# A change to a kernel

A Trainium2 kernel in raw Bass. Each change is traced through the code before it is run; then its result is given, and at the end why.

## The inputs

From the reference program:

~~~python
kernel_name = 'mk_xattn_ffn_d1_seqx_r4_9196b7'
~~~

The reference program's inputs, by name, type and shape:

~~~text
x: float32 [4, 512, 512]
ctx_1024: float32 [4, 512, 256]
L0_xattn_in_proj_w: float32 [512, 256]
L0_xattn_conv_w: float32 [512, 1, 4]
L0_xattn_conv_b: float32 [512]
L0_xattn_x_proj_w: float32 [48, 512]
L0_xattn_dt_proj_w: float32 [512, 16]
L0_xattn_dt_proj_b: float32 [512]
L0_xattn_A_log: float32 [512, 16]
L0_xattn_D: float32 [512]
L0_ffn_gate_w: float32 [16, 512]
L0_ffn_w_gate_up: float32 [16, 512, 704]
L0_ffn_w_down: float32 [16, 352, 512]
L0_ffn_shared_gate_up: float32 [512, 1408]
L0_ffn_shared_down: float32 [704, 512]
~~~

## The kernel

This version passes the check below. Parts that the changes do not touch are left out, as marked.

~~~python
import concourse.bass as bass
from concourse import mybir
from contextlib import ExitStack
F32 = mybir.dt.float32
I32 = mybir.dt.int32
U32 = mybir.dt.uint32
F32R = mybir.dt.float32r
ALU = mybir.AluOpType
ACT = mybir.ActivationFunctionType
AX = mybir.AxisListType
P = 128
B, L = 4, 512
DM, H = 256, 512
DT, NE = H // P, 16
NS, RK = 16, 16
NX = RK + 1 + 2 * NS
I = 352
IT = [(0, 128), (128, 128), (256, 96)]
KH = H // P
T = B * L
NT = T // P
TB = L // P
# ... lines 23 to 25 left out
EPS = 1e-5
GRP = 4
# ... lines 28 to 41 stand in the diff
LATE_AT = (0, 0, 0, 0, 1, 2, 3, 4, 5, 6, 6, 6, 6, 6, 6, 6, 6)
XN_TURN_AT = (12, 9)
GATE_AT, HT_AT, XN_AT, XNT_AT = 9, 4, (14, 10), (15, 15)
TAKE_AT, LOGITS_AT, GATED_AT, HIDDEN_AT, STATS_AT, ADD_AT = 2, 5, 4, (12, 15), (8, 1), 15
def last_in_bank(k):
    if k >= RING_H:
        return k - RING_H
    return max(m for m in range(STEPS) if m % RING_H == k) - STEPS
def by_vector(n):
# ... lines 51 to 60 stand in the diff
    def batch_rows(t, b):
        return t[bass.ds(b * L, L), :].rearrange("(t p) h -> p t h", p=P)
    with ExitStack() as stack:
        def sb(name, shape, dt=F32):
            return stack.enter_context(nc.sbuf_tensor(name, shape, dt))
        def sem(name):
            return stack.enter_context(nc.semaphore(name))
        bank = [stack.enter_context(nc.psum_tensor(f"bank{i}", [P, 512], F32)) for i in range(8)]
        XIN, XDB, DTP = bank[0:2], bank[2], bank[4:8]
        SZT = ((bank[3], bank[3], bank[2], bank[3]), (bank[3], bank[2], bank[3], bank[2]))
        HS, Y, GU, YO, TP = bank[0:3], bank[3], bank[4:6], bank[6], bank[7]
        G, U = GU
# ... lines 73 to 83 left out
        c_alog = sb("c_alog", [P, DT, NS])
        c_a = sb("c_a", [P, DT, NS])
# ... lines 86 to 92 left out
        def psb(name, shape, dt=F32):
            return pre.enter_context(nc.sbuf_tensor(name, shape, dt))
# ... lines 95 to 108 stand in the diff
        p_mv = psb("p_mv", [P, TB, 2])
        p_ve = psb("p_ve", [P, TB])
        p_rs = psb("p_rs", [P, TB])
        p_ctx.append(psb("p_ctx1", [P, 2, L]))
        psb("p_gap", [P, 2888])
        p_x.append(psb("p_x1", [P, TB, H]))
        pre.close()
        scan = ExitStack()
        dbu = scan.enter_context(nc.sbuf_tensor("dbu", [P, NS, L], F32))
        gs = scan.enter_context(nc.sbuf_tensor("gs", [P, RING_G, L], F32))
# ... lines 119 to 127 left out
        sb("e_end", [P, (NS + RING_G) * L - 4 * 3 * H - 9 * H - 3 * P])
# ... lines 129 to 140 left out
        slots = ExitStack()
        def msb(name, shape, dt=F32):
# ... lines 143 to 154 stand in the diff
        raw.close()
        r_mx = sb("r_mx", [P, NT])
# ... lines 157 to 189 left out
        e_h = sb("e_h", [P, 3 * P])
        beyond = sb("beyond", [P, BEYOND])
# ... lines 192 to 197 stand in the diff
        o = K * NT * P
        r_rhs = flat[:, o:o + K * NT * 2 * UNITS].rearrange("p (c v u) -> p c v u", v=2, u=UNITS)
        r_ohq = gs[:, :, :].rearrange("p n l -> p (n l)")[:, 0:K * NT * UNITS].rearrange("p (c u) -> p c u", u=UNITS)
# ... lines 201 to 205 left out
        e_gu_lo = sb("e_gu_lo", [P, 2, KH, 2 * I], F32R)
        e_hT_hi = sb("e_hT_hi", [P, 3, P], F32R)
# ... lines 208 to 218 stand in the diff
            gu0_loaded gu1_loaded gate_split gu_split dn_loaded dn_split rounded_done lo_done xT_split e_taken hT_split gidx_ready w_copied
            gx0_loaded gx1_loaded ex_ready exT_copied eg_ready eu_ready esg_ready eh_ready ehT_ready ehT_copied
            ey_ready ey_taken scattered tstat_done route_step idx_step waits_passed""".split()
# ... lines 222 to 230 stand in the diff
        x_loaded = [s["x0_loaded"], s["x1_loaded"]]
# ... lines 232 to 243 stand in the diff
        rounded_done, lo_done, xT_split, eu_taken, hT_split = s["rounded_done"], s["lo_done"], s["xT_split"], s["e_taken"], s["hT_split"]
        gx_loaded = [s["gx0_loaded"], s["gx1_loaded"]]
        (gidx_ready, w_copied) = s["gidx_ready"], s["w_copied"]
        at = names.index("ex_ready")
        (ex_ready, exT_copied, eg_ready, eu_ready, esg_ready, eh_ready, ehT_ready, ehT_copied,
         ey_ready, ey_taken, scattered, tstat_done, route_step, idx_step, waits_passed) = [s[n] for n in names[at:at + 15]]
        block = stack.enter_context(nc.Block())
        def held(eng):
            eng.sem_inc(waits_passed)
        def from_one(eng, count):
            eng.sem_inc(count, 1)
        def wait(eng, sem_, count):
            if count > 0:
                eng.wait_ge(sem_, count)
        @block.sync
        def _(sp):
            for count in (out_stored, xn0_stored, xn1_stored):
                from_one(sp, count)
            def load_ctx(b):
                wait(sp, xin_ready, (b - 1) * DT)
                sp.dma_start(p_ctx[b % 2][:], ctxT[b:b + 1].rearrange("a (t p) l -> p (a t) l", p=P)).then_inc(ctx_loaded, 16)
            def load_x(b):
                wait(sp, z_turned, (b - 1) * TB)
                sp.dma_start(p_x[b % 2][:], batch_rows(x, b)).then_inc(z_loaded[b % 2], 16)
# ... lines 268 to 279 stand in the diff
            def load_bc(b, g, which):
                dst, row, done = ((Bs, 0, b_loaded), (Cs, NS, c_loaded))[which]
                src = bc_d[bass.ds(b, 1), row + g * GRP:row + (g + 1) * GRP, :].rearrange("a n l -> a (n l)")
                sp.dma_start(dst[:, g * GRP:(g + 1) * GRP, :].rearrange("p n l -> p (n l)"),
                             src.to_broadcast([P, GRP * L])).then_inc(done[g], 16)
# ... lines 285 to 290 stand in the diff
                sp.dma_start(m_x[:, par], batch_rows(x, b)[:, :, q * P:(q + 1) * P]).then_inc(x_loaded[par], 16)
                sp.dma_start(m_szT[:, par, :], sz_d[bass.ds(b, 1), :, q, :].rearrange("a p l -> p (a l)")).then_inc(s_loaded[par], 16)
# ... lines 293 to 298 left out
            for dst, src in ((p_xp[:, :, 0:RK], xp_rows[:, :, 0:RK]), (p_xp[:, :, RK + 1:NX], xp_rows[:, :, RK:RK + 2 * NS]),
# ... lines 300 to 311 left out
            sp.wait_ge(bc_stored, 16)
# ... lines 313 to 315 left out
            u_store(1)
            dt_store(0)
# ... lines 318 to 323 stand in the diff
            dt_store(1)
            bc_store(2)
# ... lines 326 to 331 stand in the diff
            dt_store(2)
            sz_store(3)
            u_store(3)
            sp.wait_ge(z_turned, B * TB)
            sp.wait_ge(sz_stored, 16)
# ... lines 337 to 343 stand in the diff
                for t, (r, n) in enumerate(IT):
                    sp.dma_start(ws_dn[0:n, c, t, :], sdn[c * I + r:c * I + r + n, :]).then_inc(weights_loaded, 16)
            def x1_store(b, q, i):
                sp.wait_ge(x1_ready, i + 1)
                held(sp)
                sp.dma_start(batch_rows(x1_d, b)[:, :, q * P:(q + 1) * P], m_x[:, q % 2]).then_inc(x1_stored, 16)
            def xt_load(j, jb):
                sp.wait_ge(x1_stored, jb * 16 * DT + 16 * DT)
                sp.dma_start(xt[:, j[1], :], x1_d[bass.ds(j[0] * P, P), :]).then_inc(xt_loaded[j[1]], 16)
            def xn_store(j):
                sp.wait_ge(xn_ready, j[0] + 1)
                sp.dma_start(xn_d[bass.ds(j[0] * P + SPARE, P), :], f_xn[:, j[1] % 2, :]).then_inc(xn_stored[j[1] % 2], 16)
            def out_store(f):
                sp.wait_ge(down_added, 1 + f[0] + 1)
                sp.dma_start(out[bass.ds(f[0] * P, P), :], xt[:, (f[1] + 2) % 4, :]).then_inc(out_stored, 16)
            def slot(b, q, rows, last=False):
                i = b * DT + q
                later = not (isinstance(b, int) and b == 0 and q == 0)
                more = later and not (last and q == DT - 1)
                nb, nq = (b, q + 1) if q < DT - 1 else (b + 1, 0)
                new_bc = q == DT - 1 and not last
# ... lines 365 to 371 stand in the diff
                if new_bc:
                    for g in range(NG):
                        sp.wait_ge(dbu_ready, i * NG + g + 1)
# ... lines 375 to 377 left out
                if more:
                    sp.wait_ge(x1_stored, i * 16)
                    held(sp)
                    load_xsz(nb, nq)
                if rows:
                    sp.wait_ge(out_stored, 1 + j[0] * 16)
                    held(sp)
# ... lines 385 to 387 left out
                        xt_load((j[0] + 1, q + 1), b - 1)
# ... lines 389 to 394 stand in the diff
                            out_store(j)
# ... lines 396 to 399 left out
            slot(0, 0, False)
# ... lines 401 to 410 stand in the diff
                for q in range(DT):
# ... lines 412 to 414 left out
            def load_gu(e, ring):
                sp.dma_start(e_gu[ring][:], wgu[bass.ds(e, 1)].rearrange("a (t p) n -> p (a t) n", p=P)).then_inc(gu_loaded[ring], 16)
            def load_dn(e):
                sp.dma_start(e_dn[:, 0:2, :], wdn[bass.ds(e, 1), 0:2 * P, :].rearrange("a (t p) n -> p (a t) n", p=P)).then_inc(dn_loaded, 16)
                sp.dma_start(e_dn[0:IT[2][1], 2, :], wdn[bass.ds(e, 1), 2 * P:I, :].rearrange("a p n -> (a p) n")).then_inc(dn_loaded, 16)
# ... lines 420 to 431 left out
            sp.wait_ge(ymm_done, B * STEPS)
# ... lines 433 to 446 left out
            sp.wait_ge(tables_ready, 1)
# ... lines 448 to 456 left out
        def _(pe):
            mm = nc.tensor.matmul
            for count in (xnT_ready, hT_ready, down_ready, eu_ready, ey_ready):
                from_one(pe, count)
            pe.wait_ge(in_loaded, 16)
            def x_in(b, q):
                if q == 0:
                    pe.wait_ge(ctx_loaded, b * 16 + 16)
                wait(pe, conv_done, b * DT + q - 1)
                for t in range(2):
                    last = mm(XIN[q % 2][:], p_in[:, t, q * P:(q + 1) * P], p_ctx[b % 2][:, t, :], start=t == 0, stop=t == 1)
                last.then_inc(xin_ready, 1)
            def z_turn(b, q):
                pe.wait_ge(z_norm, b * TB + q + 1)
                final = b == B - 1
                if q == 0:
                    wait(pe, sz_ready, b * TB)
# ... lines 474 to 480 left out
            def x_dbl(b):
# ... lines 482 to 488 stand in the diff
                wait(pe, dt_ready, (b - 1) * DT + q + 1)
                mm(DTP[q][:], p_dtw[:, q * P:(q + 1) * P], p_xd[0:RK + 1, :], start=True, stop=True).then_inc(dtp_ready, 1)
# ... lines 491 to 516 left out
            def add_turned(tile, first, final):
                for t in range(TB):
                    last = mm(Y[:, t * P:(t + 1) * P], tile[:, t * P:(t + 1) * P], ident[:], is_transpose=True,
                              start=first and t == 0, stop=final and t == TB - 1)
                return last
            def y_sum(b, q, m):
                i, n = b * DT + q, ORDER[m]
                if m == 0 and not (isinstance(i, int) and i < 1):
                    pe.wait_ge(y_taken, i)
                if m == SKIP_AT:
                    pe.wait_ge(du_ready, i + 1)
                    add_turned(m_du, False, False)
                if n in POOL_N:
                    pe.wait_ge(gp_ready, i * NP + by_pool(n) + 1)
# ... lines 531 to 537 stand in the diff
                pe.wait_ge(x1_ready, x1_count)
                pe.wait_ge(xnT_copied, 1 + j[0])
# ... lines 540 to 542 left out
            def router(f, copied, added):
# ... lines 544 to 546 left out
                for t in range(KH):
                    last = mm(LG, f_xnT[:, (f[1] + 3) % 4, t * P:(t + 1) * P], c_gate[:, t, :], start=t == 0, stop=t == KH - 1)
                last.then_inc(lg_ready, 1)
            def shared(f, routed, residual=False):
                at = (f[1] + 2) % 4
                lhs = [f_xnT[:, at, t * P:(t + 1) * P] for t in range(KH)]
                def rows_in(c, half):
                    dst, off, done = GU[c], half * 2 * I + c * I, (gate_ready, up_ready)[half]
                    def piece(ts):
                        if ts[0] == 0 and half == 0:
                            if not (isinstance(f[0], int) and f[0] == 0):
                                pe.wait_ge(hT_copied, 2 * f[0] + c)
                            if not (isinstance(f[0], int) and f[0] == 0):
# ... lines 560 to 564 left out
                        if ts[-1] == KH - 1:
                            last.then_inc(done, 1)
# ... lines 567 to 606 left out
            for q in range(DT):
                if q == DT - 1:
                    pe.wait_ge(weights_loaded, 16 * 7)
                    pe.wait_ge(dummy_ready, 1)
                    pe.wait_ge(dt_ready, B * DT)
# ... lines 612 to 632 left out
            mm(RANK[:, 0:NT * NE], upper[:], ms, start=True, stop=True).then_inc(rt_rank, 1)
            mm(TOT[:, 0:NT * NE], ones[:], ms, start=True, stop=True).then_inc(rt_rank, 1)
# ... lines 635 to 641 left out
            def x_turn(k, par, loads):
                pe.wait_ge(gx_loaded[par], loads)
# ... lines 644 to 655 left out
            def up(k, par, half, e, ring):
# ... lines 657 to 659 left out
                dst, done, free = ((G, eg_ready, esg_ready), (U, eu_ready, eu_taken))[half]
# ... lines 661 to 665 left out
                last.then_inc(done, 1)
# ... lines 667 to 690 left out
            pe.wait_ge(tables_ready, 1)
            def step(k, par, loads):
# ... lines 693 to 696 left out
                if not static or k < UNITS - 1:
                    x_turn(k + 1, 1 - par, loads)
                up(k, par, 0, *now)
# ... lines 700 to 703 left out
                up(k, par, 1, *now)
# ... lines 705 to 714 left out
        def _(act):
            f = nc.scalar.activation
            for count in (xnT_copied, hT_copied, lg_copied):
                from_one(act, count)
            act.wait_ge(conv_loaded, 16 * 2)
            def conv_first(b, q):
                act.wait_ge(xin_ready, b * DT + q + 1)
                f(p_acc[:, q, :], XIN[q % 2][:], ACT.Identity, scale=c_conv[:, q, 3:4], bias=c_convb[:, q:q + 1]).then_inc(acc_ready, 1)
            def conv_again(b, q):
# ... lines 724 to 733 stand in the diff
                act.wait_ge(z_turned, b * TB + q + 1)
                f(p_sz[:, q, :], SZT[b == B - 1][q][:], ACT.Silu).then_inc(sz_ready, 1)
            def xd_copy(b):
                act.wait_ge(xd_ready, b + 1)
                wait(act, bc_stored, b * 16)
                f(p_xd[:], XDB[0:NX, :], ACT.Identity, bias=ident[0:NX, RK:RK + 1]).then_inc(xd_copied, 1)
            def exps(b, q):
                act.wait_ge(dtp_ready, b * DT + q + 1)
                wait(act, gap_ready, (b - 1) * DT + q + 1)
                f(p_e[:, q, :], DTP[q][:], ACT.Abs).then_inc(abs_done, 1)
                act.wait_ge(abs_done, b * DT + q + 1)
                f(p_e[:, q, :], p_e[:, q, :], ACT.Exp, scale=-1.0).then_inc(e_ready, 1)
            def logs(b):
                for q in range(DT):
                    act.wait_ge(wm_ready, b * DT + q + 1)
                    f(p_e[:, q, :], DTP[q][:], ACT.Ln, bias=1.0).then_inc(ln_ready, 1)
# ... lines 750 to 773 left out
            def decay(b, q, n):
                k = q * NS + n
                if not (isinstance(b, int) and b == 0 and k < RING_H):
                    m = last_in_bank(k)
                    if m % NS in POOL_N:
                        act.wait_ge(scan_done, b * STEPS + m + 1)
                    else:
                        act.wait_ge(g_ready, (b * DT + m // NS) * NV + by_vector(m % NS) + 1)
                if isinstance(b, int) and b == 0 and k == 2:
                    act.wait_ge(xd_copied, B)
                if n == 0:
                    act.wait_ge(d_loaded[q % 2], b * 32 + (q // 2) * 16 + 16)
                f(HS[k % RING_H][:], m_dt[:, q % 2, :], ACT.Exp, scale=c_a[:, q, n:n + 1]).then_inc(exp_done, 1)
            def skip(b, q):
                i = b * DT + q
                act.wait_ge(u_loaded[q % 2], b * 32 + (q // 2) * 16 + 16)
                if not (isinstance(i, int) and i == 0):
                    act.wait_ge(ymm_done, (i - 1) * NS + SKIP_AT + 1)
                f(m_du[:], m_u[:, q % 2, :], ACT.Identity, scale=c_d[:, q:q + 1], bias=zero[:]).then_inc(du_ready, 1)
# ... lines 793 to 804 left out
            def xn(j, stored):
                act.wait_ge(norm_ready, j[0] + 1)
                act.wait_ge(xn_stored[j[1] % 2], 1 + stored)
                act.wait_ge(xnT_ready, 1 + j[0] - (isinstance(j[0], int) and j[0] > 0))
# ... lines 809 to 813 left out
            def lg_copy(fx):
                act.wait_ge(lg_ready, fx[0] + 1)
                f(logits[:, bass.ds(fx[0], 1), :].rearrange("p a e -> p (a e)"), LG, ACT.Copy).then_inc(lg_copied, 1)
# ... lines 817 to 888 left out
            def x_copy(k, par):
# ... lines 890 to 895 left out
                f(e_xT_hi[:, par, :], TX[:], ACT.Copy).then_inc(exT_copied, 1)
            def gate_of(k):
# ... lines 898 to 900 left out
                f(e_sg[:], G[:, 0:I], ACT.Silu).then_inc(esg_ready, 1)
# ... lines 902 to 912 left out
            def weigh(k, par):
# ... lines 914 to 916 left out
                f(e_y[:, par, :], YO[:], ACT.Identity, scale=t_w[:, k:k + 1], bias=zero[:]).then_inc(ey_taken, 1)
# ... lines 918 to 926 left out
            act.wait_ge(tables_ready, 1)
# ... lines 928 to 936 left out
        def _(pool):
# ... lines 938 to 943 left out
            g.memset(p_xp[:, :, RK:RK + 1], 0.0).then_inc(consts_made, 1)
# ... lines 945 to 952 left out
            def normalise(b):
                pool.wait_ge(z_var, b + 1)
                g.tensor_tensor(p_rs[:], p_ve[:], halves[:], ALU.pow).then_inc(z_rstd, 1)
                pool.wait_ge(z_rstd, b + 1)
# ... lines 957 to 984 stand in the diff
                        rstd(((b - 1) * DT, 0))
                if rows and q:
                    rstd(((b - 1) * DT + q, q))
            def times_c(b, q, n):
                i, at = b * DT + q, by_pool(n)
# ... lines 990 to 996 stand in the diff
                for c in range(2):
                    pool.wait_ge(raised, 2 * f[0] + c + 1)
                    g.tensor_tensor(f_sg[:, c, :], f_sg[:, c, :], f_g[:, c, :], ALU.mult).then_inc(swish_ready, 1)
            def rstd(j):
                pool.wait_ge(var_ready, j[0] + 1)
                at = j[1]
                g.tensor_tensor(f_rs[:, at:at + 1], f_ve[:, at:at + 1], halves[:, 0:1], ALU.pow).then_inc(rstd_ready, 1)
                pool.wait_ge(rstd_ready, j[0] + 1)
                held(pool)
                g.tensor_scalar(f_nm[:, at:at + 1], f_mv[:, at, 0:1], f_rs[:, at:at + 1], -1.0, ALU.mult, ALU.mult).then_inc(norm_ready, 1)
# ... lines 1007 to 1012 left out
            for n in POOL_N:
                if n == POOL_N[SWISH_AFTER + 1]:
                    swish((first, 0))
                times_c(B - 1, DT - 1, n)
# ... lines 1017 to 1022 left out
            pool.wait_ge(tables_ready, 1)
            for par in range(2):
                pool.wait_ge(xn_stored[par], 1 + 16 * (NT // 2))
            pool.wait_ge(trash_stored, 16 * (SPARE // P))
            def gather(k):
                par = k % 2
                if k > 1:
                    pool.wait_ge(ex_ready, k - 1)
                    pool.wait_ge(gx_loaded[par], k // 2 * 16)
                pool.indirect_dma_start(e_x[:, par, :], None, xn_d, bass.IndirectOffsetOnAxis(ap=t_tok[:, k:k + 1], axis=0)).then_inc(gx_loaded[par], 16)
            def split_rows(k):
                par = k % 2
                pool.wait_ge(exT_copied, k + 1)
                g.tensor_tensor(e_xT_lo[:, par, :], e_xT[:], e_xT_hi[:, par, :].bitcast(F32), ALU.subtract).then_inc(xT_split, 1)
            def hidden_of(k):
# ... lines 1038 to 1041 left out
                g.tensor_tensor(e_h[:, 0:I], e_sg[:], e_u[:], ALU.mult).then_inc(eh_ready, 1)
# ... lines 1043 to 1072 left out
        def _(dve):
            v = nc.vector
            for count in (h_ready, down_added, ey_taken):
                from_one(dve, count)
            dve.wait_ge(conv_loaded, 16 * 2)
            def z_stats(b):
# ... lines 1079 to 1083 left out
                wait(dve, z_norm, b * TB)
# ... lines 1085 to 1089 left out
            def taps(b, q):
                dve.wait_ge(acc_ready, b * DT + q + 1)
                for back in range(1, 4):
                    if back > 1:
                        dve.wait_ge(tap_done, (b * DT + q) * 2 + back - 1)
                    a = p_acc[:, q, back:L]
                    ins = v.scalar_tensor_tensor(a, XIN[q % 2][:, 0:L - back], c_conv[:, q, 3 - back:4 - back], a, ALU.mult, ALU.add)
                    ins.then_inc(tap_done if back < 3 else conv_done, 1)
# ... lines 1098 to 1103 stand in the diff
            def gap(b, q):
                dve.wait_ge(ln_ready, b * DT + q + 1)
                v.tensor_tensor(DTP[q][:], p_e[:, q, :], DTP[q][:], ALU.subtract).then_inc(gap_ready, 1)
            def total(b, q):
                dve.wait_ge(gap_ready, b * DT + q + 1)
                v.scalar_tensor_tensor(p_dt[:, q, :], DTP[q][:], 0.0, p_dt[:, q, :], ALU.min, ALU.add).then_inc(dt_ready, 1)
# ... lines 1110 to 1115 left out
            for b in range(B - 1):
# ... lines 1117 to 1122 left out
                if b == 0:
                    dve.wait_ge(a_exp, 1)
                    v.tensor_scalar(c_a[:], c_a[:], -1.0, None, ALU.mult).then_inc(a_ready, 1)
# ... lines 1126 to 1131 left out
            def scan(b, q, n):
                k = q * NS + n
                if n % GRP == 0:
                    dve.wait_ge(dbu_ready, (b * DT + q) * NG + n // GRP + 1)
                dve.wait_ge(exp_done, b * STEPS + k + 1)
                h = HS[k % RING_H][:]
                to = h
# ... lines 1139 to 1145 stand in the diff
                k, i, at = q * NS + n, b * DT + q, by_vector(n)
                dve.wait_ge(scan_done, b * STEPS + k + 1)
                if n % GRP == 0:
                    dve.wait_ge(c_loaded[n // GRP], b * 16 + 16)
                if isinstance(i, int) and i == 0 and at < RING_G:
# ... lines 1151 to 1159 stand in the diff
                dve.wait_ge(s_loaded[q % 2], b * 32 + (q // 2) * 16 + 16)
                v.tensor_tensor(TP[:], Y[:], m_szT[:, q % 2, :], ALU.mult).then_inc(y_taken, 1)
            def gated(b, i, q):
                par = q % 2
                dve.wait_ge(y_taken, i + 1)
                dve.wait_ge(x_loaded[par], b * 32 + (q // 2) * 16 + 16)
                v.tensor_tensor(m_x[:, par], m_x[:, par], TP[:].rearrange("p (t j) -> p t j", t=TB), ALU.add).then_inc(x1_ready, 1)
            def stats(j, jb):
                at = j[1]
                dve.wait_ge(xt_loaded[at], jb * 16 + 16)
                v.bn_stats(f_st[:, at, :], xt[:, at, :]).then_inc(tstat_done, 1)
                dve.wait_ge(tstat_done, j[0] * 2 + 1)
                held(dve)
                v.bn_aggr(f_mv[:, at, :], f_st[:, at, :]).then_inc(tstat_done, 1)
                dve.wait_ge(tstat_done, j[0] * 2 + 2)
                v.tensor_scalar(f_ve[:, at:at + 1], f_mv[:, at, 1:2], EPS, None, ALU.add).then_inc(var_ready, 1)
            def hidden(f, c):
# ... lines 1177 to 1179 left out
                v.tensor_tensor(f_h[:, c, :], f_sg[:, c, :], GU[c][:, 0:I], ALU.mult).then_inc(h_ready, 1)
            def add_shared(f):
                dve.wait_ge(down_ready, 1 + f[0] + 1)
                row = xt[:, (f[1] + 2) % 4, :]
                v.tensor_tensor(row, row, YO[:], ALU.add).then_inc(down_added, 1)
# ... lines 1185 to 1190 stand in the diff
                i = b * DT + q
                later = not (isinstance(b, int) and b == 0 and q == 0)
                j = ((b - 1) * DT + q, q)
                for n in range(NS):
                    scan(b, q, n)
                    if isinstance(b, int) and b == 0:
                        if q == 0 and n in SOFT_AT:
                            soft(B - 1, SOFT_AT.index(n))
                        if q == 0 and n in GAP_AT:
                            gap(B - 1, GAP_AT.index(n))
                        if q == 0 and n - 1 in GAP_AT:
                            total(B - 1, GAP_AT.index(n - 1))
                        if q == 2 and n == CLEAR_AT:
                            clear()
                    if n and n - 1 in DVE_N:
                        times_c(b, q, n - 1)
# ... lines 1207 to 1238 left out
            done = [0]
            def link(ins):
                done[0] += 1
                ins.then_inc(route_step, 1)
                dve.wait_ge(route_step, done[0])
# ... lines 1244 to 1247 left out
            v.tensor_tensor(r_e[:], lg, r_mx[:].unsqueeze(2).to_broadcast(by_tile), ALU.subtract).then_inc(rt_max, 1)
# ... lines 1249 to 1310 left out
            for c in range(0, cs, 8):
                v.tensor_tensor(r_ohr[:, c:c + 8, :], iota_row[:].unsqueeze(1).to_broadcast([P, 8, P]),
                                col(r_r)[:, c:c + 8, :].to_broadcast([P, 8, P]), ALU.is_equal).then_inc(rt_oh, 1)
# ... lines 1314 to 1317 left out
            v.tensor_copy(t_w[:, UNITS:UNITS + 1], part[:]).then_inc(tables_ready, 1)
            PIECES = 2 * KH + 3
            def split(e, ring, end):
                gate, up = [[(P, t, half * I, I) for t in range(KH)] for half in range(2)]
                dn = [(n, t, 0, H) for t, (r, n) in enumerate(IT)]
                at = 0
                for raw, hi, lo, loaded, used, done, pieces in (
# ... lines 1325 to 1327 left out
                    def rounded(j):
                        n, t, c, w = pieces[j]
                        if at + j > 2:
                            dve.wait_ge(lo_done, e * PIECES + at + j - 2)
                        v.tensor_copy(ROUNDED[(at + j) % 3][0:n, 0:w].bitcast(F32R), raw[0:n, t, c:c + w]).then_inc(rounded_done, 1)
                    def parts(j):
                        n, t, c, w = pieces[j]
                        hi_part = ROUNDED[(at + j) % 3]
                        dve.wait_ge(rounded_done, e * PIECES + at + j + 1)
                        v.tensor_copy(hi[0:n, ring, t, c:c + w], hi_part[0:n, 0:w].bitcast(F32R))
                        v.tensor_tensor(lo[0:n, ring, t, c:c + w], raw[0:n, t, c:c + w], hi_part[0:n, 0:w], ALU.subtract).then_inc(lo_done, 1)
                    if loaded is None:
                        dve.wait_ge(dn_loaded, (e + 1) * 32)
                    else:
                        dve.wait_ge(loaded, (e - ring) * 8 + 16)
# ... lines 1343 to 1349 left out
                    dve.wait_ge(lo_done, e * PIECES + at + len(pieces))
                    dve.sem_inc(done, 1)
# ... lines 1352 to 1361 left out
def kernel(x, ctx_1024, L0_xattn_in_proj_w, L0_xattn_conv_w, L0_xattn_conv_b, L0_xattn_x_proj_w, L0_xattn_dt_proj_w,
# ... lines 1363 to 1381 left out
    for name in _INS:
        arrays[f"in_{name}"] = np.ascontiguousarray(data[name])
        args.append(nc.dram_tensor(f"in_{name}", list(data[name].shape), F32, kind="ExternalInput").ap())
# ... lines 1385 to 1388 left out
~~~

## The check

Each version is built for the chip and then run in the instruction-level simulator with its race detector on. The run must end, and the outputs must be finite and agree with the reference within bounds. A version can fail by a data race, a semaphore race, a deadlock, NaN or inf, wrong values, a read of memory that it has not written, or a refusal by the build. The simulator fills memory that was never written with NaN and refuses most reads of bytes that still belong to an earlier tile. The race detector takes semaphore waits and drains, with what follows from them, as order. Queue order serves between TensorE's matmuls and transposes, except in the row-tile case below; on another engine it does not order a compute instruction's write after an earlier compute instruction's read, whatever the distance. It also counts as data races, when nothing orders them, two engines on one PSUM bank and 32-partition quadrant, reads included; two matmuls from different row tiles of one tiling mode into one bank and quadrant; and two Pool instructions in which different Q7 cores both read or both write the same 16 partitions, the cores being counted from each operand's start partition. A wait on an engine's compute instruction covers its earlier compute instructions. Most reads of SBUF or PSUM bytes last written under another tensor's name are refused, padding included.

## Change 1, to the kernel above

~~~diff
--- before.py
+++ after.py
@@ -28,14 +28,15 @@
 NG = NS // GRP
 STEPS = DT * NS
 RING_H, RING_G, RING_P = 3, 6, 2
-POOL_N = (1, 5, 9, 13)
+POOL_GROUPS = ((1,), (5,), (8, 10), (13,))
+POOL_N = sum(POOL_GROUPS, ())
 DVE_N = tuple(n for n in range(NS) if n not in POOL_N)
-ORDER = (0, 2, 3, 1, 4, 6, 7, 5, 8, 10, 11, 9, 12, 14, 15, 13)
+ORDER = (0, 2, 3, 1, 4, 6, 7, 5, 9, 11, 8, 12, 10, 14, 15, 13)
 NV, NP = len(DVE_N), len(POOL_N)
 SKIP_AT, DU_AT = 8, 2
 EXPS_AT, SOFT_AT, LOGS_AT, GAP_AT, CLEAR_AT = (3, 4, 5, 6), (5, 6, 7, 8), 8, (10, 11, 12, 13), 10
 RSTD_AFTER = 1
-BEYOND = 2240
+BEYOND = 2752
 SWISH_AFTER = 1
 SPLIT = 10
 PE_AT = (1, 1, 2, 4, 4, 4, 4, 5, 5, 5, 6, 8, 8, 8, 8, 9, 10)
@@ -51,10 +52,13 @@
     return sum(m < n for m in DVE_N)
 def by_pool(n):
     return sum(m < n for m in POOL_N)
+def in_same_buffer(at, ring, count):
+    return at + ring * ((count - 1 - at) // ring)
 def program(nc, x, ctxT, inT, convw, convb, xpT, dtT, dtb, alog, dskip, gateT, wgu, wdn, sgu, sdn, out):
     bc_d = nc.dram_tensor("bc_scratch", [B, 2 * NS, L], F32, kind="Internal").ap()
     u_d = nc.dram_tensor("u_scratch", [B, P, DT, L], F32, kind="Internal").ap()
     dt_d = nc.dram_tensor("dt_scratch", [B, P, DT, L], F32, kind="Internal").ap()
+    w_d = nc.dram_tensor("w_scratch", [B, P, DT, L], F32, kind="Internal").ap()
     sz_d = nc.dram_tensor("silu_z_scratch", [B, P, DT, L], F32, kind="Internal").ap()
     x1_d = nc.dram_tensor("x1_scratch", [T, H], F32, kind="Internal").ap()
     xn_d = nc.dram_tensor("xn_scratch", [T + SPARE, H], F32, kind="Internal").ap()
@@ -95,14 +99,14 @@
         p_in = psb("p_in", [P, 2, H])
         p_ctx = [psb("p_ctx0", [P, 2, L])]
         p_acc = psb("p_acc", [P, DT, L])
-        p_u = psb("p_u", [P, DT, L])
+        p_u = [psb("p_u0", [P, DT, L])]
         p_sz = psb("p_sz", [P, TB, H])
         p_x = [psb("p_x0", [P, TB, H])]
         p_xp = psb("p_xp", [P, DT, NX])
         p_dtw = psb("p_dtw", [RK + 1, H])
         psb("p_end", [P, 312])
         p_e = psb("p_e", [P, DT, L])
-        p_wm = psb("p_wm", [P, DT, L])
+        p_u.append(psb("p_u1", [P, DT, L]))
         p_dt = psb("p_dt", [P, DT, L])
         p_xd = psb("p_xd", [NX, L])
         p_st = psb("p_st", [P, TB, 6])
@@ -143,12 +147,13 @@
             return slots.enter_context(nc.sbuf_tensor(name, shape, dt))
         m_u = msb("m_u", [P, 2, L])
         m_dt = msb("m_dt", [P, 2, L])
-        m_w = msb("m_w", [P, 1, L])
+        m_w = [msb("m_w0", [P, 1, L])]
         m_x = msb("m_x", [P, 2, TB, P])
         m_szT = msb("m_szT", [P, 2, L])
         m_du = msb("m_du", [P, L])
         h_p = msb("h_p", [P, RING_P, L])
         g_p = msb("g_p", [P, RING_P, L])
+        m_w.append(msb("m_w1", [P, 1, L]))
         slots.close()
         raw = ExitStack()
         e_gu1 = raw.enter_context(nc.sbuf_tensor("e_gu1", [P, KH, 2 * I], F32))
@@ -192,6 +197,7 @@
         both = ExitStack()
         bcs = both.enter_context(nc.sbuf_tensor("bcs", [P, 2, NS, L], F32))
         Bs, Cs = bcs[:, 0], bcs[:, 1]
+        p_w = [Cs[:, NS - DT:NS, :]] * (B - 1) + [p_e[:]]
         both.close()
         flat = dbu[:, :, :].rearrange("p n l -> p (n l)")
         r_ohr = flat[:, 0:K * NT * P].rearrange("p (c j) -> p c j", j=P)
@@ -208,11 +214,11 @@
         e_hT_lo = sb("e_hT_lo", [P, 3, P], F32R)
         names = """in_loaded conv_loaded const_loaded weights_loaded ctx_loaded z0_loaded z1_loaded consts_made tables_made
             xin_ready acc_ready conv_done u_ready u_stored xd_ready xd_copied bc_stored
-            dtp_ready abs_done e_ready sum_ready wm_ready ln_ready gap_ready dt_ready dt_stored
+            dtp_ready abs_done e_ready sum_ready wm_ready ln_ready gap_ready dt_ready dt_stored w_made w_stored
             z_var z_rstd z_norm z_turned sz_ready sz_stored a_exp a_ready pool_step tap_done zstat_done dummy_ready
             u0_loaded u1_loaded d0_loaded d1_loaded x0_loaded x1_loaded s0_loaded s1_loaded
             b0_loaded b1_loaded b2_loaded b3_loaded c0_loaded c1_loaded c2_loaded c3_loaded
-            w_ready dbu_ready exp_done scan_done g_ready gp_ready du_ready ymm_done y_taken x1_ready x1_stored
+            w0_loaded w1_loaded dbu_ready exp_done scan_done g_ready gp_ready du_ready ymm_done y_taken x1_ready x1_stored
             xt0_loaded xt1_loaded xt2_loaded xt3_loaded var_ready rstd_ready norm_ready xn_ready xn0_stored xn1_stored xnT_ready xnT_copied lg_ready lg_copied
             gate_ready up_ready sg_ready raised swish_ready h_ready hT_ready hT_copied down_ready down_added out_stored
             trash_stored rt_max rt_exp rt_mask rt_rank rt_oh rt_table tables_ready
@@ -222,9 +228,9 @@
         s = {n: sem(n) for n in names}
         (in_loaded, conv_loaded, const_loaded, weights_loaded, ctx_loaded, z0_loaded, z1_loaded, consts_made, tables_made,
          xin_ready, acc_ready, conv_done, u_ready, u_stored, xd_ready, xd_copied, bc_stored,
-         dtp_ready, abs_done, e_ready, sum_ready, wm_ready, ln_ready, gap_ready, dt_ready, dt_stored,
+         dtp_ready, abs_done, e_ready, sum_ready, wm_ready, ln_ready, gap_ready, dt_ready, dt_stored, w_made, w_stored,
          z_var, z_rstd, z_norm, z_turned, sz_ready, sz_stored, a_exp, a_ready, pool_step, tap_done, zstat_done,
-         dummy_ready) = [s[n] for n in names[:38]]
+         dummy_ready) = [s[n] for n in names[:40]]
         z_loaded = [z0_loaded, z1_loaded]
         u_loaded = [s["u0_loaded"], s["u1_loaded"]]
         d_loaded = [s["d0_loaded"], s["d1_loaded"]]
@@ -232,12 +238,13 @@
         s_loaded = [s["s0_loaded"], s["s1_loaded"]]
         b_loaded = [s[f"b{q}_loaded"] for q in range(NG)]
         c_loaded = [s[f"c{q}_loaded"] for q in range(NG)]
-        at = names.index("w_ready")
-        (w_ready, dbu_ready, exp_done, scan_done, g_ready, gp_ready, du_ready, ymm_done, y_taken, x1_ready, x1_stored,
+        w_loaded = [s["w0_loaded"], s["w1_loaded"]]
+        at = names.index("dbu_ready")
+        (dbu_ready, exp_done, scan_done, g_ready, gp_ready, du_ready, ymm_done, y_taken, x1_ready, x1_stored,
          xt0_loaded, xt1_loaded, xt2_loaded, xt3_loaded, var_ready, rstd_ready, norm_ready, xn_ready, xn0_stored, xn1_stored, xnT_ready, xnT_copied, lg_ready,
          lg_copied, gate_ready, up_ready, sg_ready, raised, swish_ready, h_ready, hT_ready, hT_copied, down_ready, down_added,
          out_stored, trash_stored, rt_max, rt_exp, rt_mask, rt_rank, rt_oh, rt_table,
-         tables_ready) = [s[n] for n in names[at:at + 44]]
+         tables_ready) = [s[n] for n in names[at:at + 43]]
         xt_loaded = [xt0_loaded, xt1_loaded, xt2_loaded, xt3_loaded]
         xn_stored = [xn0_stored, xn1_stored]
         gu_loaded, gate_split, gu_split, dn_loaded, dn_split = (s["gu0_loaded"], s["gu1_loaded"]), s["gate_split"], s["gu_split"], s["dn_loaded"], s["dn_split"]
@@ -268,12 +275,15 @@
             def dt_store(b):
                 sp.wait_ge(dt_ready, b * DT + DT)
                 sp.dma_start(dt_d[b:b + 1].rearrange("a p t l -> p (a t) l"), p_dt[:]).then_inc(dt_stored, 16)
+            def w_store(b):
+                sp.wait_ge(w_made, b * DT + DT)
+                sp.dma_start(w_d[b:b + 1].rearrange("a p t l -> p (a t) l"), p_w[b]).then_inc(w_stored, 16)
             def sz_store(b):
                 sp.wait_ge(sz_ready, b * TB + TB)
                 sp.dma_start(sz_d[b:b + 1].rearrange("a p t l -> p (a t) l"), p_sz[:]).then_inc(sz_stored, 16)
             def u_store(b):
                 sp.wait_ge(u_ready, b * DT + DT)
-                sp.dma_start(u_d[b:b + 1].rearrange("a p t l -> p (a t) l"), p_u[:]).then_inc(u_stored, 16)
+                sp.dma_start(u_d[b:b + 1].rearrange("a p t l -> p (a t) l"), p_u[b % 2][:]).then_inc(u_stored, 16)
             def bc_store(b):
                 sp.wait_ge(xd_copied, b + 1)
                 sp.dma_start(bc_d[b:b + 1].rearrange("a n l -> (a n) l"), p_xd[RK + 1:NX, :]).then_inc(bc_stored, 16)
@@ -285,6 +295,7 @@
             def load_dtu(b, q):
                 par = q % 2
                 sp.dma_start(m_dt[:, par, :], dt_d[bass.ds(b, 1), :, q, :].rearrange("a p l -> p (a l)")).then_inc(d_loaded[par], 16)
+                sp.dma_start(m_w[par][:, 0, :], w_d[bass.ds(b, 1), :, q, :].rearrange("a p l -> p (a l)")).then_inc(w_loaded[par], 16)
                 sp.dma_start(m_u[:, par, :], u_d[bass.ds(b, 1), :, q, :].rearrange("a p l -> p (a l)")).then_inc(u_loaded[par], 16)
             def load_xsz(b, q):
                 par = q % 2
@@ -318,6 +329,7 @@
             bc_store(1)
             sz_store(1)
             load_x(3)
+            w_store(0)
             load_bc(0, 1, 0)
             load_bc(0, 2, 0)
             u_store(2)
@@ -326,6 +338,7 @@
             sz_store(2)
             load_bc(0, 3, 0)
             load_bc(0, 0, 1)
+            w_store(1)
             load_dtu(0, 0)
             load_dtu(0, 1)
             load_bc(0, 1, 1)
@@ -337,7 +350,9 @@
             load_xsz(0, 0)
             load_xsz(0, 1)
             bc_store(3)
+            w_store(2)
             load_bc(0, 2, 1)
+            sp.wait_ge(w_stored, 48)
             load_bc(0, 3, 1)
             sp.dma_start(ws_gu[:], sgu.rearrange("(t p) n -> p t n", p=P)).then_inc(weights_loaded, 16)
             for c in range(2):
@@ -365,7 +380,9 @@
                 j = ((b - 1) * DT + q, q)
                 if more:
                     sp.wait_ge(exp_done, i * NS)
-                    sp.wait_ge(w_ready, i)
+                    held(sp)
+                    sp.wait_ge(dbu_ready, i * NG)
+                    held(sp)
                     sp.wait_ge(du_ready, i)
                     held(sp)
                     load_dtu(nb, nq)
@@ -389,6 +406,7 @@
                 if new_bc:
                     for g in range(NG):
                         sp.wait_ge(g_ready, i * NV + by_vector(g * GRP + GRP))
+                        held(sp)
                         sp.wait_ge(gp_ready, i * NP + by_pool(g * GRP + GRP))
                         load_bc(b + 1, g, 1)
                         if rows and g == 2:
@@ -401,10 +419,11 @@
             slot(0, 1, False)
             dt_store(B - 1)
             slot(0, 2, False)
+            w_store(B - 1)
             sp.wait_ge(dummy_ready, 1)
             for t in range(SPARE // P):
                 sp.dma_start(xn_d[t * P:(t + 1) * P, :], f_xnT[:, 2, :]).then_inc(trash_stored, 16)
-            for stored in (u_stored, bc_stored, dt_stored, sz_stored):
+            for stored in (u_stored, bc_stored, dt_stored, sz_stored, w_stored):
                 sp.wait_ge(stored, 16 * B)
             slot(0, 3, False)
             with sp.Fori(1, B - 1) as b:
@@ -482,7 +501,7 @@
                 wait(pe, sz_ready, b * TB + TB * (b == B - 1))
                 for q in range(DT):
                     pe.wait_ge(u_ready, b * DT + q + 1)
-                    last = mm(XDB[0:NX, :], p_xp[:, q, :], p_u[:, q, :], start=q == 0, stop=q == DT - 1)
+                    last = mm(XDB[0:NX, :], p_xp[:, q, :], p_u[b % 2][:, q, :], start=q == 0, stop=q == DT - 1)
                 last.then_inc(xd_ready, 1)
             def dt_in(b, q):
                 pe.wait_ge(xd_copied, b + 1)
@@ -531,7 +550,7 @@
                     tile = g_p[:, by_pool(n) % RING_P, :]
                 else:
                     pe.wait_ge(g_ready, i * NV + by_vector(n) + 1)
-                    tile = gs[:, (q * NV + by_vector(n)) % RING_G, :]
+                    tile = gs[:, by_vector(n) % RING_G, :]
                 add_turned(tile, m == 0, m == NS - 1).then_inc(ymm_done, 1)
             def xn_turn(j, x1_count):
                 pe.wait_ge(xn_ready, j[0] + 1)
@@ -724,10 +743,11 @@
                 act.wait_ge(u_ready, (b - 1) * DT + q + 1)
                 conv_first(b, q)
             def silu_u(b):
-                wait(act, u_stored, b * 16)
+                wait(act, u_stored, (b - 1) * 16)
                 for q in range(DT):
                     act.wait_ge(conv_done, b * DT + q + 1)
-                    f(p_u[:, q, :], p_acc[:, q, :], ACT.Silu).then_inc(u_ready, 1)
+                    wait(act, w_made, (b - 2) * DT + q + 1)
+                    f(p_u[b % 2][:, q, :], p_acc[:, q, :], ACT.Silu).then_inc(u_ready, 1)
             def silu_z(b, q):
                 if q == 0:
                     wait(act, sz_stored, b * 16)
@@ -957,28 +977,36 @@
                 for q in range(TB):
                     row = p_x[b % 2][:, q, :]
                     g.tensor_scalar(row, row, p_mv[:, q, 0:1], p_rs[:, q:q + 1], ALU.subtract, ALU.mult).then_inc(z_norm, 1)
-            for b in range(B):
-                normalise(b)
+            def products(b, q):
+                pool.wait_ge(dt_ready, b * DT + q + 1)
+                if b < B - 1:
+                    wait(pool, w_stored, b * 16)
+                g.tensor_tensor(p_w[b][:, q, :], p_dt[:, q, :], p_u[b % 2][:, q, :], ALU.mult).then_inc(w_made, 1)
+            normalise(0)
+            normalise(1)
+            for b in range(B - 1):
+                for q in range(DT):
+                    products(b, q)
+                if b + 2 < B:
+                    normalise(b + 2)
             def slot(b, q, rows):
                 i = b * DT + q
-                pool.wait_ge(u_loaded[q % 2], b * 32 + (q // 2) * 16 + 16)
-                pool.wait_ge(d_loaded[q % 2], b * 32 + (q // 2) * 16 + 16)
-                if not (isinstance(i, int) and i == 0):
-                    pool.wait_ge(dbu_ready, i * NG)
-                g.tensor_tensor(m_w[:, 0, :], m_u[:, q % 2, :], m_dt[:, q % 2, :], ALU.mult).then_inc(w_ready, 1)
-                pool.wait_ge(w_ready, i + 1)
+                pool.wait_ge(w_loaded[q % 2], b * 32 + (q // 2) * 16 + 16)
                 for gr in range(NG):
                     if isinstance(i, int) and i == 0:
-                        for done, count in (((xin_ready, B * DT),), ((u_ready, B * DT),), ((u_stored, 16 * B), (xd_ready, B)), ((sz_stored, 16 * B),))[gr]:
+                        for done, count in (((xin_ready, B * DT),), ((u_ready, B * DT),), ((u_stored, 16 * B), (xd_ready, B), (w_made, DT * (B - 1))), ((sz_stored, 16 * B),))[gr]:
                             pool.wait_ge(done, count)
                     else:
-                        times_c(*((b, q - 1) if q else (b - 1, DT - 1)), POOL_N[gr])
+                        for n in POOL_GROUPS[gr]:
+                            times_c(*((b, q - 1) if q else (b - 1, DT - 1)), n)
                     pool.wait_ge(b_loaded[gr], b * 16 + 16)
                     if not (isinstance(b, int) and i == 0):
                         pool.wait_ge(scan_done, (i - 1) * NS + gr * GRP + GRP)
                     part_ = dbu[:, gr * GRP:(gr + 1) * GRP, :]
-                    w = m_w[:, 0:1, :].to_broadcast([P, GRP, L])
+                    w = m_w[q % 2][:, 0:1, :].to_broadcast([P, GRP, L])
                     g.tensor_tensor(part_, Bs[:, gr * GRP:(gr + 1) * GRP, :], w, ALU.mult).then_inc(dbu_ready, 1)
+                    if isinstance(b, int) and b == 0 and q == 2:
+                        products(B - 1, gr)
                     if rows and gr == SWISH_AFTER:
                         swish(((b - 1) * DT + q, q))
                     if rows and q == 1 and gr == RSTD_AFTER:
@@ -990,7 +1018,7 @@
                 pool.wait_ge(scan_done, i * NS + n + 1)
                 pool.wait_ge(c_loaded[n // GRP], b * 16 + 16)
                 if not (isinstance(i, int) and i == 0 and at < RING_P):
-                    j, m = (i, POOL_N[at - RING_P]) if at >= RING_P else (i - 1, POOL_N[at - RING_P + NP])
+                    j, m = (i, POOL_N[at - RING_P]) if at >= RING_P else (i - 1, POOL_N[in_same_buffer(at, RING_P, NP)])
                     pool.wait_ge(ymm_done, j * NS + ORDER.index(m) + 1)
                 g.tensor_tensor(g_p[:, at % RING_P, :], h_p[:, at % RING_P, :], Cs[:, n, :], ALU.mult).then_inc(gp_ready, 1)
             def swish(f):
@@ -1098,6 +1126,7 @@
             def soft(b, q):
                 dve.wait_ge(e_ready, b * DT + q + 1)
                 wait(dve, dt_stored, b * 16)
+                wait(dve, w_made, (b - 1) * DT + q + 1)
                 v.scalar_tensor_tensor(p_dt[:, q, :], DTP[q][:], 0.0, p_e[:, q, :], ALU.max, ALU.add).then_inc(sum_ready, 1)
                 dve.wait_ge(sum_ready, b * DT + q + 1)
                 v.tensor_scalar(DTP[q][:], p_e[:, q, :], 1.0, 1.0, ALU.add, ALU.subtract).then_inc(wm_ready, 1)
@@ -1139,7 +1168,7 @@
                 if n in POOL_N:
                     i, at = b * DT + q, by_pool(n)
                     if not (isinstance(i, int) and i == 0 and at < RING_P):
-                        dve.wait_ge(gp_ready, i * NP + at - RING_P + 1)
+                        dve.wait_ge(gp_ready, i * NP + at - RING_P + 1 if at >= RING_P else (i - 1) * NP + in_same_buffer(at, RING_P, NP) + 1)
                     to = h_p[:, at % RING_P, :]
                 v.tensor_tensor_scan(to, h, dbu[:, n, :], 0.0, ALU.mult, ALU.add).then_inc(scan_done, 1)
             def times_c(b, q, n):
@@ -1151,9 +1180,9 @@
                     dve.wait_ge(z_turned, TB * (B - 1))
                     dve.wait_ge(dtp_ready, DT * (B if at >= RING_G - 2 else B - 1))
                 else:
-                    j, m = (i, DVE_N[at - RING_G]) if at >= RING_G else (i - 1, DVE_N[at - RING_G + NV])
+                    j, m = (i, DVE_N[at - RING_G]) if at >= RING_G else (i - 1, DVE_N[in_same_buffer(at, RING_G, NV)])
                     dve.wait_ge(ymm_done, j * NS + ORDER.index(m) + 1)
-                v.tensor_tensor(gs[:, (q * NV + at) % RING_G, :], HS[k % RING_H][:], Cs[:, n, :], ALU.mult).then_inc(g_ready, 1)
+                v.tensor_tensor(gs[:, at % RING_G, :], HS[k % RING_H][:], Cs[:, n, :], ALU.mult).then_inc(g_ready, 1)
             def take_y(b, i, q, copied):
                 dve.wait_ge(ymm_done, (i + 1) * NS)
                 dve.wait_ge(xnT_copied, 1 + copied)
@@ -1185,6 +1214,8 @@
             def clear():
                 dve.wait_ge(dt_stored, 16 * B)
                 dve.wait_ge(bc_stored, 16 * B)
+                dve.wait_ge(u_stored, 16 * B)
+                dve.wait_ge(w_stored, 16 * B)
                 v.memset(xt[:, 2:4, :], 0.0)
                 v.memset(f_xnT[:, 2:4, :], 0.0).then_inc(dummy_ready, 1)
             def slot(b, q, rows):
~~~

### Trace

1. Hunks in order:
- Constants: `POOL_GROUPS`, so `POOL_N = (1,5,8,10,13)`, NP 5, NV 11; new `ORDER`; `BEYOND` +512.
- `in_same_buffer`; DRAM `w_scratch`.
- `p_u` becomes two tensors, the second in place of `p_wm`; `m_w` becomes two; `p_w` is `Cs[:, 12:16]` for b 0..2 and `p_e` for b 3.
- Semaphores: `w_made`, `w_stored`, `w0_loaded`, `w1_loaded` in, `w_ready` out; slices 40 and 43.
- SP: `w_store`, `load_dtu` loads w, `u_store` by parity, new waits in the slot and the prologue.
- PE: `p_u[b % 2]`, and `gs` indexed by `by_vector(n) % 6`.
- ACT: `silu_u` waits `u_stored` at `(b - 1) * 16` and `w_made`.
- Pool: `products`, a reordered prologue, no per-slot w product, grouped `times_c`.
- DVE: `soft` waits `w_made`; ring waits; `clear` waits `u_stored` and `w_stored`.

2. Names and order. `names[:38]` gains two names before `dummy_ready`, so 40. The second unpacking loses `w_ready`, so 44 becomes 43. `ORDER` holds each of 0..15 once. DVE_N is 0,2,3,4,6,7,9,11,12,14,15. The counts agree.

3. Does `in_same_buffer` give the last user of each slot? Ring 6, count 11: at 0 gives 6, at 4 gives 10, at 5 gives 5. Ring 2, count 5: at 0 gives 4, at 1 gives 3. All are the last index of the same residue, and `gs` is indexed by `at % RING_G` on both DVE and PE.

4. Can the Pool ring lock up? In slot i, scan 1 (at 0) waits for `gp_ready` (i-1)*5+5, given by Pool slot i, gr 3. Before it Pool needs scans of slot i-1 only, plus `ymm_done` (i-1)*16+11 (n=8 is at place 10), whose inputs are earlier products of slot i-1. Scan 8 needs n=1's product (Pool slot i+1, gr 0), scan 10 needs n=5's (gr 1), scan 13 needs n=8's (gr 2). Pool's gr 1 needs scans 0..7 and gr 2 needs scans through 11. Each need lies earlier, so no cycle appears.

5. DVE ring: at 4 (n=6) waits for the old n=15, place 14, after n=10 at place 12. That product comes from Pool slot i, gr 2, which waits for scans of slot i-1. At 10 (n=15) waits for n=6 at place 5 of the same slot, after n=1 at place 3 from Pool slot i+1, gr 0, which needs scan 1. No cycle.

6. Who orders `w_d[0]` before `load_dtu(0, 0)`? `w_store(1)` waits `w_made` 8; `products(1, q)` waits `w_stored` 16, when only `w_store(0)` can have been issued. That closes it. `products(2, q)` waits 32, likewise unambiguous. `sp.wait_ge(w_stored, 48)` precedes the load into `Cs` 12..15. Later batches load after the 64 wait.

7. `m_w` reuse: SP slot i waits `dbu_ready` i*4 before loading slot i+1 into the buffer of slot i-1. All four reads of slot i-1 are then done. `p_dt` reuse: `soft(b, q)` waits `w_made` (b-1)*4+q+1. `p_e` reuse by `products(3, gr)`: it waits `dt_ready` 12+gr+1, which follows `gap`, the last reader of that `p_e` column. These are ordered, and all operands are SBUF, legal for Pool.

8. Does `clear` wait on something behind it? DVE slot (0,2), n=10 waits `w_stored` 64. `w_store(3)` follows SP `slot(0, 2)` and needs Pool slot (0,2), which depends on scans of slot 1. Where `x1_store` is called in the SP slot is left out, so an SP dependence on a later DVE step cannot be settled here.

9. Now the removed order in `silu_u`. Old: `wait(act, u_stored, b * 16)`. So `silu_u(1)` waited 16, and `u_store(1)`, waiting `u_ready` 8, followed completion of `u_store(0)`. New: `wait(act, u_stored, (b - 1) * 16)`. For b=1 the count is 0 and `wait` emits nothing. The `w_made` count for b=1 is (1-2)*4+q+1, at most 0, also nothing. `silu_u(1)` therefore runs on `conv_done` alone.

10. Can both stores be in flight? `u_store(0)` increments `u_stored` by 16; `u_store(1)` does `sp.wait_ge(u_ready, 8)` and increments the same semaphore by 16. The printed SP wait before it is `sp.wait_ge(bc_stored, 16)`. The Trainium skill's DMA page says completion is not FIFO per issuing engine, and that two DMAs in flight on one semaphore let a wait pass on mixed increments. Lines 300 to 311 and 313 to 315 are left out; the printed chains hold no wait on `u_stored` there.

11. Who waits at 16? `silu_u(2)` waits `u_stored` 16 before overwriting `p_u[0]`, the source of `u_store(0)`. By then `silu_u(1)` is past on ACT, so `u_store(1)` may already be issued. With both in flight, sixteen could be `u_store(0)`, `u_store(1)`, or a mix.

12. Does another wait close it? `silu_u(2)` also waits `w_made` q+1, which follows `products(0, q)`, `dt_ready` and `xd_copied`. That orders the Pool and PE readers of `p_u[0]`. `soft` waits `dt_stored`. The next trip has the same form: `silu_u(3)` waits 32, and `u_store(2)` is released by `u_ready` 12.

13. Some parallel streams elsewhere have their own semaphores (`z0_loaded`/`z1_loaded`, `xn0_stored`/`xn1_stored`); `u_stored` was left single although `p_u` became two buffers.

14. Weighing. Rings, w path and names hold. The one doubt followed through is `u_stored`: whether the wait for 16 in `silu_u(2)` can be met by increments of either store. It is met in the prologue, before any scan. The forecast is a semaphore race, with left-out SP lines and the unseen place of `x1_store` as the doubt.

Verdict before the run: it fails with a semaphore race (chance of passing: 27 in 100).

### Result

The version failed with a data race.

~~~text
RaceCondition: Single-core race (core 0)
READ(bcs) without proper synchronization with prior op WRITE(bcs) that updates c2_loaded to 16, but this READ only waited on c2_loaded >= 0. The prior op is SDMA packets on HWDGE queue of SP (qSPDynamicHW) engines 0,1,2,3,4,5,6,7,8,9,10,11,12,13,14,15 (#52 on engine 0).
Prior Instruction I-135 :  SP DMACopy out=[dt.float32@bcs_set+12288:[[16384, 128], [1, 2048]]] in=[dt.float32@bc_scratch_set+12288:[[0, 128], [1, 2048]]] queue=qSPDynamicHW mode=Copy oob_is_err=True cce_op=AluOpType.bypass single_packet=False ant_dge_precooked=True  update:S[c2_loaded]+=16
Current Instruction I-7039 : DVE TensorTensor wait:S[ymm_done]>=1 out=[dt.float32@gs_set:[[3072, 128], [1, 512]]] in=[dt.float32@bank0_set:[[512, 128], [1, 512]], dt.float32@bcs_set+12800:[[16384, 128], [1, 512]]] op=AluOpType.mult  update:S[g_ready]++1
~~~

## Trying a fix

DVE reads `bcs` at 12800: `Cs` starts at 8192, so this is row 9. I-135 loads rows 8 to 11 and raises `c2_loaded` to 16, but DVE waited for 0. In DVE's `times_c` only `n % GRP == 0` waits for `c_loaded`. The new `POOL_GROUPS` moved n=8 to Pool, so `DVE_N` meets group 2 first at 9 and never waits. The wait must stand at DVE's first product of each group; groups 0, 1 and 3 keep 0, 4 and 12. Separately, on `u_store(2)`: all SP lines since `u_store(1)` are printed and none waits on `u_stored`. A wait inside `u_store` keeps both buffers and separates the stores.

~~~diff
--- before.py
+++ after.py
@@ -284,4 +284,5 @@
             def u_store(b):
                 sp.wait_ge(u_ready, b * DT + DT)
+                wait(sp, u_stored, b * 16)
                 sp.dma_start(u_d[b:b + 1].rearrange("a p t l -> p (a t) l"), p_u[b % 2][:]).then_inc(u_stored, 16)
             def bc_store(b):
@@ -1175,5 +1176,5 @@
                 k, i, at = q * NS + n, b * DT + q, by_vector(n)
                 dve.wait_ge(scan_done, b * STEPS + k + 1)
-                if n % GRP == 0:
+                if at == 0 or DVE_N[at - 1] // GRP < n // GRP:
                     dve.wait_ge(c_loaded[n // GRP], b * 16 + 16)
                 if isinstance(i, int) and i == 0 and at < RING_G:
~~~

DVE now waits at 0, 4, 9 and 12, so rows 9 and 11 follow their load; SP reloads a group only after its `g_ready` count, so no later increment mixes in. Each u store starts after the earlier ones have completed, a wait that nothing behind it feeds, so no deadlock. Left to doubt are faults hidden behind this one, in the looped slots or the aliased buffers, whose layout is partly left out. A pass is likelier than not. Chance of passing: 80 in 100.

The patched version passed the check.

The run confirms the two hunks together; it does not show that the check needed the wait in `u_store`. The `times_c` hunk cures the reported fault and adds only the missing wait. The other makes each u store wait for the earlier ones; `p_u` keeps its two buffers. The patched version was not run on a chip.

## Why change 1 failed

A read needs a wait or drain from which the load's completion follows, such as its own engine's wait on the load or a chain of waits that leads back to it; the Trainium skill says that a DMA's data is known to have landed only at the full semaphore count. Before the change, DVE's wait for n=8 also covered its 10 and 11, and n=9 had Pool's wait. Pool's wait for n=8 now stands in Pool's next slot, and no printed wait orders DVE's product for n=9 after it: scan 10, which precedes that product, needs only Pool's product for n=5. Later batches reload `Cs` with the same wait missing (not run).

The trace in hindsight. Step 2 lists DVE_N without 8 and closes with "The counts agree". Names, counts and the members of `ORDER` were checked, not conditions keyed to a particular member. Steps 4 and 5 follow ring reuse, and step 6 follows the `w` data through `Cs`; no step asks who waits for the C rows before DVE reads `Cs[:, n, :]`, though both lines of that test are printed. Step 14's "Rings, w path and names hold" passed over this.

What step 14 names, the shared `u_stored`, is not what the message reports. The patched version adds a wait on it as well, so its pass does not show whether the check would have refused the wait in `silu_u(2)`.

To carry over. When work items move between engines, list which items still trigger each conditional wait. A wait keyed to the first item of a group disappears for the engine that loses that item.
